# A change to a kernel

A Trainium2 kernel in raw Bass. Each change is traced through the code before it is run; then its result is given, and at the end why.

## The inputs

The reference program's inputs, by name, type and shape:

~~~text
L0_attn_x: float32 [2, 1024, 128]
L0_attn_miu_x: float32 [1, 1, 128]
L0_attn_lambda_: float32 [5, 1, 1, 128]
L0_attn_A_lora: float32 [128, 160]
L0_attn_B_lora: float32 [5, 32, 128]
L0_attn_td_miu: float32 [1, 1, 128]
L0_attn_td_A: float32 [128, 64]
L0_attn_td_B: float32 [64, 128]
L0_attn_u: float32 [2, 64]
L0_attn_Wr: float32 [128, 128]
L0_attn_Wk: float32 [128, 128]
L0_attn_Wv: float32 [128, 128]
L0_attn_Wg: float32 [128, 128]
L0_attn_Wo: float32 [128, 128]
L0_attn_gn_gamma: float32 [128]
L0_attn_gn_beta: float32 [128]
L0_ffn_router_w: float32 [128, 16]
L0_ffn_w1: float32 [16, 128, 256]
L0_ffn_b1: float32 [16, 256]
L0_ffn_w2: float32 [16, 256, 128]
L0_ffn_b2: float32 [16, 128]
L0_c: float32 [2, 128]
L0_wmod: float32 [128, 768]
L1_attn_Wq: float32 [128, 512]
L1_attn_Wk: float32 [128, 512]
L1_attn_Wv: float32 [128, 512]
L1_attn_Wo: float32 [512, 128]
L1_ffn_gate_w: float32 [8, 128]
L1_ffn_w1: float32 [8, 128, 704]
L1_ffn_w2: float32 [8, 704, 128]
L1_ffn_w3: float32 [8, 128, 704]
L1_c: float32 [2, 128]
L1_wmod: float32 [128, 768]
~~~

## The kernel

This version passes the check below. Parts that the changes do not touch are left out, as marked.

~~~python
from contextlib import ExitStack
import numpy as np
import concourse.bass as bass
from concourse import mybir
F32 = mybir.dt.float32
I32 = mybir.dt.int32
U32 = mybir.dt.uint32
ALU = mybir.AluOpType
ACT = mybir.ActivationFunctionType
AX = mybir.AxisListType
P = 128
BATCH, SEQ, C = 2, 1024, 128
# ... lines 13 to 15 left out
RW_HEADS, RW_DIM = 2, 64
LORA = 32
MIXES = 5
TD_RANK = 64
LEAF = 32
GN_EPS = 1e-5 * RW_HEADS
# ... lines 22 to 39 left out
def shape_constants():
# ... lines 41 to 46 left out
    parts["head2"] = (row // RW_DIM == col // RW_DIM)
# ... lines 48 to 51 left out
    s, t = row % LEAF, np.arange(LEAF)[None, :]
# ... lines 53 to 63 left out
    at, cols = {}, 0
    for name, a in parts.items():
        at[name] = (cols, cols + a.shape[1])
        cols += a.shape[1]
    return at, np.concatenate([np.asarray(a, np.float32) for a in parts.values()], axis=1)
CONST_AT, _ = shape_constants()
CONST_COLS = max(b for _, b in CONST_AT.values())
def bass_adaln_stack(nc, t, out):
    ctx = ExitStack()
    with ctx:
        def sb(name, shape, dt=F32):
            return ctx.enter_context(nc.sbuf_tensor(name, shape, dt))
        def sem(name):
            return ctx.enter_context(nc.semaphore(name))
# ... lines 78 to 87 left out
        quad = ctx.enter_context(nc.psum_tensor("quad", [P, 4, 512], F32))
        bank = [quad[:, i, :] for i in range(4)]
        bank.append(None)
        pair = ctx.enter_context(nc.psum_tensor("pair", [P, 1024], F32))
        bank[4] = ctx.enter_context(nc.psum_tensor("bank6", [P, 512], F32))
# ... lines 93 to 100 left out
        t["moe1_acc"] = nc.dram_tensor("moe1_acc", (BATCH * SEQ + P, C), F32, kind="Internal").ap()
# ... lines 102 to 110 left out
        with nc.cleanup_on_exit():
            rwkv_phase(nc, t, const, x_bc, eps_pow, mod_col, mod_row, bank, pair, cst, W0T, s_w0, mv0, rstd0, W1, s_w1, W2,
                       s_w2, sbw[:, 0], h_all, blank, s_fill)
        halves = [pair[:, 0:512], pair[:, 512:1024]]
        with nc.sbuf_tensor("hT_all", [P, TILES, P], F32) as hT_all:
            with nc.cleanup_on_exit():
                expert_phase(nc, t, x_sb, h_all, eps_pow, mod_row, mod_col, bank + halves, cst, hT_all)
            with nc.cleanup_on_exit():
                layer1_phase(nc, t, x_sb, x_bc, eps_pow, sbw[:, 1], mod_row, quad, bank, pair, cst, hT_all, W1, s_w1,
                             W2, s_w2, s_fill, blank, out)
def rwkv_parameters(t):
    return {
        "lamb": ([P, MIXES], t["lambda_cols"]),
# ... lines 124 to 128 left out
        "a_lora": ([P, MIXES * LORA], t["L0_attn_A_lora"]),
        "b_pad": ([P, MIXES, C], t["b_lora_rows"].rearrange("f k n -> k f n")),
# ... lines 131 to 134 left out
def setup_phase(nc, t, const, x_sb, eps_pow, mod_col, mod_row, sbw, bank, cst, W0T, s_w0, mv, rstd,
                blank):
    with ExitStack() as ctx:
        def sb(name, shape, dt=F32):
            return ctx.enter_context(nc.sbuf_tensor(name, shape, dt))
# ... lines 140 to 189 left out
        def _(dve):
# ... lines 191 to 207 left out
            for layer in range(2):
                dve.wait_ge(s_rows, layer + 1)
                rows = bank[1 + layer][:, :].rearrange("p (g b n) -> p g b n", g=2, b=BATCH)
# ... lines 211 to 213 left out
                dve.tensor_scalar(sgn[:, layer], rows, 0.0, 2.0, ALU.is_ge, ALU.mult).then_inc(s_clamp, 1)
# ... lines 215 to 220 left out
                                     in1=absr[:, :, :, :, :].rearrange("p l g b n -> p (l g b n)"),
                                     op0=ALU.add, op1=ALU.mult).then_inc(s_clamp, 1)
            for layer in range(2):
                srows = bank[3 + layer][:, :].rearrange("p (k b n) -> p k b n", k=2, b=BATCH)
                dve.tensor_scalar(sbw[:, layer, 0], srows[:, 0], 0.0, None, ALU.add).then_inc(s_clamp, 1)
                dve.tensor_scalar(sbw[:, layer, 1], srows[:, 1], 1.0, None, ALU.add).then_inc(s_clamp, 1)
            dve.wait_ge(s_clamp, 11)
            dve.wait_ge(s_colv, 4)
        @block.tensor
        def _(pe):
            pe.wait_ge(s_silu, 3)
            pe.wait_ge(s_wmod, 16)
            for layer in range(2):
                for n, part in enumerate((0, 1, 3, 4)):
                    at = (layer * 4 + n) * 2
                    last = pe.matmul(bank[0][:, at:at + 2], wmod[:, layer, part * C:(part + 1) * C],
                                     silu_c[:, layer, :], start=True, stop=True)
            last.then_inc(s_cols, 1)
            for layer in range(2):
                for g, part in enumerate((2, 5)):
                    for b in range(BATCH):
                        at = (g * 2 + b) * C
                        pe.matmul(bank[1 + layer][:, at:at + C], silu_c[:, layer, b:b + 1].to_broadcast([P, P]),
                                  wmod[:, layer, part * C:(part + 1) * C], start=True, stop=True)
                for k, part in enumerate((3, 4)):
                    for b in range(BATCH):
                        at = (k * 2 + b) * C
                        last = pe.matmul(bank[3 + layer][:, at:at + C], silu_c[:, layer, b:b + 1].to_broadcast([P, P]),
                                         wmod[:, layer, part * C:(part + 1) * C], start=True, stop=True)
                last.then_inc(s_rows, 1)
def rwkv_phase(nc, t, const, x_bc, eps_pow, mod_col, mod_row, bank, pair, cst, W0T, s_w0, mv, rstd, W1, s_w1, W2, s_w2, sbw,
               h_all, blank, s_fill):
    with ExitStack() as ctx:
        def sb(name, shape, dt=F32):
            return ctx.enter_context(nc.sbuf_tensor(name, shape, dt))
        def sem(name):
            return nc.alloc_semaphore(name)
        N = BATCH * P
        lamb, miu, td_miu, bonus, gamma, beta = (W0T[n] for n in ("lamb", "miu", "td_miu", "bonus", "gamma", "beta"))
        a_lora, b_pad, td_a, td_b, wT = (W0T[n] for n in ("a_lora", "b_pad", "td_a", "td_b", "wT"))
        xn = sb("xn", [P, BATCH, C])
        hT = sb("hT", [P, BATCH, P + 1])
# ... lines 263 to 269 stand in the diff
        rl1 = [sb(f"rl{m}", [P, N]) for m in range(1, LEVELS + 1)]
        kl1 = [sb(f"kl{m}", [P, N]) for m in range(1, LEVELS + 1)]
        tot1 = [sb(f"tot{m}", [P, N >> m]) for m in range(1, LEVELS + 1)]
        rls = [[sb(f"rl0_{q}", [P, N])] + rl1 for q in range(2)]
        kls = [[sb(f"kl0_{q}", [P, N])] + kl1 for q in range(2)]
        tots = [[sb(f"tot0_{q}", [P, N])] + tot1 for q in range(2)]
        rd = sb("rd", [P, N])
        kd = sb("kd", [P, N])
        vs = [sb(f"v_sb{q}", [P, BATCH, C]) for q in range(2)]
        eg = sb("eg", [P, N])
        gT = sb("gT", [P, N])
        prod = sb("prod", [P, 4, 160])
        leafs = sb("leafs", [P, 4, LEAF])
        att = sb("att", [P, 4, P])
        ktm = sb("ktm", [P, BATCH, P])
        state = sb("state", [P, BATCH, P])
        kv = sb("kv", [P, BATCH, P])
        gst = sb("gst", [P, 4, 6])
        gmv = sb("gmv", [P, 4, 2])
        grs = sb("grs", [P, 4])
        yn = sb("yn", [P, BATCH, C])
        zT = sb("zT", [P, BATCH, P])
        gated = sb("gated", [P, BATCH, C])
        s_zero = sem("s_zero")
        s_xn = sem("s_xn")
        s_xt = sem("s_xt")
        s_ht = sem("s_ht")
        s_dxa = sem("s_dxa")
        s_xm = sem("s_xm")
        s_lora = sem("s_lora")
        s_lh = sem("s_lh")
        s_mix = sem("s_mix")
        s_scaled = sem("s_scaled")
        s_xx = sem("s_xx")
        s_proj = sem("s_proj")
        s_td = sem("s_td")
        s_tw = sem("s_tw")
        s_ew = sem("s_ew")
        s_evac = sem("s_evac")
        s_diag = sem("s_diag")
        s_r = sem("s_r")
        s_k = sem("s_k")
        s_tot = sem("s_tot")
        s_rc = sem("s_rc")
        s_leafmm = sem("s_leafmm")
        s_prod = sem("s_prod")
        s_leaf = sem("s_leaf")
        s_att = sem("s_att")
        s_off = sem("s_off")
        s_ktT = sem("s_ktT")
        s_ktm = sem("s_ktm")
        s_kv = sem("s_kv")
        s_state = sem("s_state")
        s_gn = sem("s_gn")
        s_grs = sem("s_grs")
        s_yn = sem("s_yn")
        s_zt = sem("s_zt")
        s_z = sem("s_z")
        s_zg = sem("s_zg")
        s_o = sem("s_o")
        s_gate = sem("s_gate")
        s_gated = sem("s_gated")
        s_gT = sem("s_gT")
        s_iter = sem("s_iter")
        h_bc = h_all[:, :, :].rearrange("p (b c) n -> p b c n", b=BATCH)
        nst = sb("nst", [P, BATCH, 6])
        nmv = sb("nmv", [P, BATCH, 2])
        nrstd = sb("nrstd", [P, BATCH])
        s_nst, s_nrstd, s_nmod = sem("s_nst"), sem("s_nrstd"), sem("s_nmod")
        block = ctx.enter_context(nc.Block())
        flat = "p b n -> p (b n)"
        lv = [mm for mm in range(LEVELS)]
        def halves(a, m):
# ... lines 343 to 348 stand in the diff
                sp.dma_start(W1[n][:, :], t["L1_attn_W" + n]).then_inc(s_w1, 16)
            sp.dma_start(W1["o"][:, :, :], t["L1_attn_Wo"].rearrange("(j p) n -> p j n", p=P)).then_inc(s_w1, 16)
            w2e = W2[:, :].rearrange("p (e n) -> p e n", e=E1_LIVE)
            for u in range(3):
                a, w = u * 2 * P, min(2 * P, F1 - u * 2 * P)
                for k, n in enumerate(("w1", "w3")):
                    sp.dma_start(w2e[:, :, 2 * a + k * w:2 * a + (k + 1) * w],
                                 t["moe_" + n][:, :, a:a + w].rearrange("e k n -> k e n")).then_inc(s_w2, 16)
            for e in range(E1_LIVE):
                sp.dma_start(w2e[:, e, 2 * F1:2 * F1 + FULL1 * C].rearrange("p (f n) -> p f n", f=FULL1), t["moe_w2"][e, 0:FULL1 * P, :].rearrange("(f p) n -> p f n", p=P))\
                    .then_inc(s_w2, 16)
            sp.dma_start(w2e[0:TAIL1, :, 2 * F1 + FULL1 * C:], t["moe_w2"][:, FULL1 * P:F1, :].rearrange("e p n -> p e n"))\
                .then_inc(s_w2, 16)
            sp.dma_start(t["moe1_slots"].rearrange("(q p) n -> p q n", p=P),
                         blank[:, None, :].to_broadcast([P, SLOTS1 // P, PAY])).then_inc(s_fill, 16)
        LOADS = 16 * len(W0T)
        def start(eng, i):
            if not isinstance(i, int) or i:
                eng.wait_ge(s_state, i * 3)
            eng.wait_ge(s_gT, i + 1)
        def steps(eng, front, step, tail):
            front()
            step(0, 0, True, False)
            for j in range(0, CHUNKS // 2 - 1):
                step(j * 2 + 1, 1, True, True)
                step(j * 2 + 2, 0, True, True)
            step(CHUNKS - 1, 1, False, True)
            for part in tail:
                part(CHUNKS - 1, 1)
        @block.vector
        def _(dve):
            dve.wait_ge(s_w0, LOADS)
            dve.memset(state[:, :, :], 0.0).then_inc(s_zero, 1)
            dve.memset(att[:, :, :], 0.0).then_inc(s_zero, 1)
            dve.memset(hT[:, :, P:P + 1], 0.0).then_inc(s_zero, 1)
            dve.wait_ge(s_zero, 3)
            def norm(n):
                dve.tensor_copy(hT[:, :, 0:1], hT[:, :, P:P + 1]).then_inc(s_xn, 1)
                for b in range(BATCH):
                    dve.tensor_scalar(xn[:, b, :], x_bc[:, b, bass.ds(n, 1), :],
                                      mv[:, bass.ds(n + b * CHUNKS, 1), 0:1], rstd[:, bass.ds(n + b * CHUNKS, 1)],
                                      ALU.subtract, ALU.mult).then_inc(s_xn, 1)
            def lora_input(n):
                dve.wait_ge(s_dxa, n + 1)
                dve.scalar_tensor_tensor(out=xm[:, :, :], in0=dxa[:, :, :], scalar=miu[:, 0:1], in1=hT[:, :, 1:],
# ... lines 394 to 404 stand in the diff
                                         op1=ALU.mult).then_inc(s_gate, 1)
            def front():
                norm(0)
                lora_input(0)
                mix(0)
            y = bank[5][:, 0:N].rearrange("p (u n) -> p u n", u=4)
            def statistics(n, q):
                for u in range(4):
                    dve.bn_stats(gst[:, u, :], y[:, u, :]).then_inc(s_gn, 1)
                dve.wait_ge(s_gn, n * 8 + 4)
                dve.nop(nofuse=True)
                for u in range(4):
                    dve.bn_aggr(gmv[:, u, :], gst[:, u, :]).then_inc(s_gn, 1)
            def normalise(n, q):
                dve.wait_ge(s_grs, n * 2 + 2)
                for u in range(4):
                    dve.tensor_scalar(yn[:, u // 2, (u % 2) * RW_DIM:(u % 2 + 1) * RW_DIM], y[:, u, :], gmv[:, u, 0:1],
                                      grs[:, u:u + 1], ALU.subtract, ALU.mult).then_inc(s_yn, 1)
            def output(n, q):
                dve.wait_ge(s_o, n + 1)
                dve.wait_ge(s_iter, n + 1)
                dve.scalar_tensor_tensor(out=gated[:, :, :], in0=bank[4][:, 0:N].rearrange("p (b n) -> p b n", b=BATCH),
                                         scalar=0.5, in1=mod_row[:, 0, 0], op0=ALU.mult, op1=ALU.mult)\
                    .then_inc(s_gated, 1)
            def moe_input(n, q):
                dve.wait_ge(s_iter, n + 2)
                for b in range(BATCH):
                    dve.bn_stats(nst[:, b, :], x_bc[:, b, bass.ds(n, 1), :]).then_inc(s_nst, 1)
                dve.wait_ge(s_nst, n * 4 + 2)
                dve.nop(nofuse=True)
                for b in range(BATCH):
                    dve.bn_aggr(nmv[:, b, :], nst[:, b, :]).then_inc(s_nst, 1)
                dve.wait_ge(s_nst, n * 4 + 4)
                for b in range(BATCH):
                    dve.scalar_tensor_tensor(out=h_bc[:, b, bass.ds(n, 1), :], in0=x_bc[:, b, bass.ds(n, 1), :],
                                             scalar=nmv[:, b, 0:1], in1=sbw[:, 1, b:b + 1, :], op0=ALU.subtract,
                                             op1=ALU.mult).then_inc(s_nmod, 1)
                dve.wait_ge(s_nrstd, n * 2 + 2)
                dve.wait_ge(s_nmod, n * 4 + 2)
                for b in range(BATCH):
                    hn = h_bc[:, b, bass.ds(n, 1), :]
                    dve.scalar_tensor_tensor(out=hn, in0=hn, scalar=nrstd[:, b:b + 1], in1=sbw[:, 0, b:b + 1, :],
                                             op0=ALU.mult, op1=ALU.add).then_inc(s_nmod, 1)
            def step(i, q, prepare, tail):
                rl, kl, tot = rls[q], kls[q], tots[q]
# ... lines 450 to 454 left out
                rh, kh = halves(rl[0], 0), halves(kl[0], 0)
# ... lines 456 to 459 left out
                for m in lv:
# ... lines 461 to 466 left out
                    dve.tensor_tensor(halves(rl[m + 1], m)[:, :, 1], halves(rl[m], m)[:, :, 1],
# ... lines 468 to 479 left out
                scores = pair[:, :].rearrange("p (u n) -> p u n", u=4)
# ... lines 481 to 484 left out
                dve.tensor_reduce(leafs[:, :, :], prod[:, :, :].rearrange("p u (l n) -> p u n l", n=LEAF), AX.X,
                                  ALU.add).then_inc(s_leaf, 1)
                dve.wait_ge(s_leaf, i + 1)
                for k in range(4):
                    rows = slice(k * LEAF, (k + 1) * LEAF)
                    dve.tensor_copy(att[rows, :, rows], leafs[rows, :, :]).then_inc(s_att, 1)
# ... lines 491 to 501 left out
        def _(pool):
            pool.sem_inc(s_iter, 1)
            def difference(n):
                pool.wait_ge(s_ht, n * 2 + 2)
                pool.wait_ge(s_xn, n * 3 + 1)
                pool.tensor_tensor(dxa[:, :, :], hT[:, :, 0:P], hT[:, :, 1:], ALU.subtract).then_inc(s_dxa, 1)
            def mix(n):
                for f in range(MIXES):
                    pool.wait_ge(s_scaled, n * MIXES + (f + 1))
                    pool.tensor_tensor(xx[:, f], xx[:, f], hT[:, :, 1:], ALU.add).then_inc(s_xx, 1)
# ... lines 512 to 527 left out
                pool.tensor_tensor(x_bc[:, :, bass.ds(n, 1), :], x_bc[:, :, bass.ds(n, 1), :],
                                   gated[:, :, None, :], ALU.add).then_inc(s_iter, 1)
            def moe_deviation(n, q):
                pool.wait_ge(s_nst, n * 4 + 4)
                pool.nop(nofuse=True)
                pool.tensor_scalar(nrstd[:, :], nmv[:, :, 1], LN_EPS, None, ALU.add).then_inc(s_nrstd, 1)
                pool.wait_ge(s_nrstd, n * 2 + 1)
                pool.tensor_tensor(nrstd[:, :], nrstd[:, :], eps_pow[:, 0:BATCH], ALU.pow).then_inc(s_nrstd, 1)
            def step(i, q, prepare, tail):
                kl, tot = kls[q], tots[q]
                start(pool, i)
                for m in lv:
                    if m:
                        pool.wait_ge(s_tot, i * LEVELS + m)
                        pool.wait_ge(s_k, i * LEVELS + m)
                        pool.wait_ge(s_rc, i * 2 * LEVELS + 2 * m)
                    pool.tensor_tensor(halves(kl[m + 1], m)[:, :, 0], halves(kl[m], m)[:, :, 0],
                                       per(tot[m], m)[:, :, 1:2].to_broadcast([P, N >> (m + 1), 1 << m]),
                                       ALU.mult).then_inc(s_k, 1)
                    if prepare and m == 1:
                        difference(i + 1)
                    if tail and m == 0:
                        deviation(i - 1, 1 - q)
                    if tail and m == 2:
                        gated_heads(i - 1, 1 - q)
                if tail:
                    add(i - 1, 1 - q)
                if prepare:
                    mix(i + 1)
                if tail:
                    moe_deviation(i - 1, 1 - q)
            steps(pool, front, step, (deviation, gated_heads, add, moe_deviation))
            pool.wait_ge(s_iter, CHUNKS + 1)
        @block.scalar
        def _(act):
            act.wait_ge(s_w0, LOADS)
            def modulate(n):
                act.wait_ge(s_xt, n + 1)
                act.wait_ge(s_xn, n * 3 + 1)
                for b in range(BATCH):
                    act.activation(hT[:, b, 1:], bank[1][:, b * P:(b + 1) * P], ACT.Identity,
                                   bias=mod_col[:, 0, 0, b:b + 1], scale=mod_col[:, 0, 1, b:b + 1]).then_inc(s_ht, 1)
# ... lines 570 to 576 stand in the diff
            def take_k_v(n, q):
                act.wait_ge(s_proj, n * 3 + 1)
                act.activation(kls[q][0][:, :], bank[2][:, 0:N], ACT.Copy).then_inc(s_evac, 1)
                act.activation(vs[q][:, :, :], bank[2][:, N:2 * N].rearrange("p (b n) -> p b n", b=BATCH),
                               ACT.Copy).then_inc(s_evac, 1)
            def take_decay_r_g(n, q):
                act.wait_ge(s_td, n * 2 + 2)
                act.activation(ew[:, :], bank[1][:, N:2 * N], ACT.Exp, bias=td_miu[:, 0:1]).then_inc(s_ew, 1)
                act.wait_ge(s_ew, n * 2 + 1)
                act.activation(tots[q][0][:, :], ew[:, :], ACT.Exp, scale=-1.0).then_inc(s_ew, 1)
                act.wait_ge(s_proj, n * 3 + 2)
                act.activation(rls[q][0][:, :], bank[3][:, 0:N], ACT.Copy).then_inc(s_evac, 1)
                act.wait_ge(s_proj, n * 3 + 3)
                act.activation(eg[:, :], bank[0][:, N:2 * N], ACT.Tanh, scale=0.5).then_inc(s_gT, 1)
            def front():
                modulate(0)
                lora_tanh(0)
                decay_tanh(0)
                take_k_v(0, 0)
                take_decay_r_g(0, 0)
            def scale_heads(n, q):
                act.wait_ge(s_zt, n + 1)
                act.activation(zT[:, :, :], bank[4][:, N:2 * N].rearrange("p (b n) -> p b n", b=BATCH), ACT.Identity,
                               bias=beta[:, 0:1], scale=gamma[:, 0:1]).then_inc(s_z, 1)
            def step(i, q, prepare, tail):
                rl, kl = rls[q], kls[q]
                start(act, i)
                for m in lv:
                    if m:
                        act.wait_ge(s_r, i * LEVELS + m)
                        act.wait_ge(s_k, i * LEVELS + m)
                        act.wait_ge(s_rc, i * 2 * LEVELS + 2 * m)
                    act.activation(halves(rl[m + 1], m)[:, :, 0], halves(rl[m], m)[:, :, 0],
                                   ACT.Copy).then_inc(s_rc, 1)
                    act.activation(halves(kl[m + 1], m)[:, :, 1], halves(kl[m], m)[:, :, 1],
                                   ACT.Copy).then_inc(s_rc, 1)
                    if prepare and m == 0:
                        modulate(i + 1)
                    if tail and m == 1:
                        scale_heads(i - 1, 1 - q)
                    if prepare and m == 3:
                        lora_tanh(i + 1)
                act.wait_ge(s_ktT, i + 1)
                act.activation(ktm[:, :, :], bank[4][:, 0:N].rearrange("p (b n) -> p b n", b=BATCH),
                               ACT.Copy).then_inc(s_ktm, 1)
                if prepare:
                    decay_tanh(i + 1)
                    take_k_v(i + 1, 1 - q)
                scores = pair[:, :].rearrange("p (u n) -> p u n", u=4)
                act.wait_ge(s_leaf, i + 1)
                act.activation(att[0:64, :, 64:128], scores[0:64, :, 160:224], ACT.Copy).then_inc(s_off, 1)
                act.activation(att[0:32, :, 32:64], scores[0:32, :, 224:256], ACT.Copy).then_inc(s_off, 1)
                act.activation(att[64:96, :, 96:128], scores[64:96, :, 224:256], ACT.Copy).then_inc(s_off, 1)
                if prepare:
                    take_decay_r_g(i + 1, 1 - q)
            steps(act, front, step, (scale_heads,))
        @block.tensor
        def _(pe):
            pe.wait_ge(s_w0, LOADS)
            def transpose_x(n):
                pe.wait_ge(s_xn, n * 3 + 3)
                for b in range(BATCH):
                    last = pe.transpose(bank[1][:, b * P:(b + 1) * P], xn[:, b, :], cst("ident"))
                last.then_inc(s_xt, 1)
# ... lines 641 to 658 stand in the diff
                          stop=True).then_inc(s_td, 1)
                pe.wait_ge(s_xx, n * MIXES + 3)
                pe.matmul(bank[2][:, 0:N], wT[:, 0, :], xx[:, 1].rearrange(flat), start=True, stop=True)
                for b in range(BATCH):
                    last = pe.matmul(bank[2][:, N + b * P:N + (b + 1) * P], xx[:, 2, b, :], wT[:, 1, :], start=True,
                                     stop=True)
                last.then_inc(s_proj, 1)
                pe.wait_ge(s_tw, n + 1)
                pe.matmul(bank[1][:, N:2 * N], td_b[:, :], tw[:, :], start=True, stop=True).then_inc(s_td, 1)
                pe.wait_ge(s_xx, n * MIXES + 4)
                pe.matmul(bank[3][:, 0:N], wT[:, 2, :], xx[:, 3].rearrange(flat), start=True,
                          stop=True).then_inc(s_proj, 1)
                pe.wait_ge(s_xx, n * MIXES + 5)
                pe.matmul(bank[0][:, N:2 * N], wT[:, 3, :], xx[:, 4].rearrange(flat), start=True,
                          stop=True).then_inc(s_proj, 1)
            def front():
                transpose_x(0)
                lora(0)
                mix(0)
                project(0)
            def leaf_scores(slot, k_op, r_op):
                for u in range(4):
                    h, b = u // 2, u % 2
                    rows = slice(h * RW_DIM, (h + 1) * RW_DIM)
                    for k in range(4):
                        cols = slice(b * P + k * LEAF, b * P + (k + 1) * LEAF)
                        pe.matmul(pair[k * LEAF:(k + 1) * LEAF, u * 256 + slot * LEAF:u * 256 + (slot + 1) * LEAF],
                                  k_op[rows, cols], r_op[rows, cols], start=True, stop=True,
                                  tile_position=(h * RW_DIM, k * LEAF))
            def transpose_heads(n, q):
                pe.wait_ge(s_yn, n * 4 + 4)
                for b in range(BATCH):
                    last = pe.transpose(bank[4][:, N + b * P:N + (b + 1) * P], yn[:, b, :], cst("ident"))
                last.then_inc(s_zt, 1)
            def keep_busy(count):
                for _ in range(count):
                    pe.matmul(bank[4][:, 0:N], cst("ident"), const[:, 0:N], start=True, stop=True)
            def output(n, q):
                pe.wait_ge(s_zg, n + 1)
                for b in range(BATCH):
                    last = pe.matmul(bank[4][:, b * P:(b + 1) * P], zT[:, b, :], wT[:, 4, :], start=True, stop=True)
                last.then_inc(s_o, 1)
            def step(i, q, prepare, tail):
                rl, kl, v_sb = rls[q], kls[q], vs[q]
                if tail:
                    keep_busy(5)
                start(pe, i)
                if prepare:
                    transpose_x(i + 1)
                if tail:
                    keep_busy(2)
                pe.wait_ge(s_diag, i * 4 + 4)
                pe.nop(nofuse=True)
                leaf_scores(0, kd, rd)
                for m in (1, 2, 3, 4):
                    pe.wait_ge(s_r, i * LEVELS + m)
                    pe.wait_ge(s_k, i * LEVELS + m)
                    pe.wait_ge(s_rc, i * 2 * LEVELS + 2 * m)
                    pe.nop(nofuse=True)
                    leaf_scores(m, kl[m], rl[m])
                    if tail and m == 1:
                        keep_busy(2)
                        transpose_heads(i - 1, 1 - q)
                    if prepare and m == 2:
                        lora(i + 1)
                    if tail and m == 3:
                        output(i - 1, 1 - q)
                if prepare:
                    mix(i + 1)
                pe.wait_ge(s_r, i * LEVELS + 6)
# ... lines 729 to 745 stand in the diff
                pe.wait_ge(s_rc, i * 2 * LEVELS + 14)
                if tail:
                    pe.wait_ge(s_gated, i)
                for b in range(BATCH):
                    last = pe.transpose(bank[4][:, b * P:(b + 1) * P], kl[7][:, b * P:(b + 1) * P], cst("ident"))
                last.then_inc(s_ktT, 1)
                if prepare:
                    project(i + 1)
                pe.wait_ge(s_att, i * 4 + 4)
                pe.wait_ge(s_off, i * 3 + 3)
                for b in range(BATCH):
                    pe.matmul(bank[5][:, b * P:(b + 1) * P], rl[7][:, b * P:(b + 1) * P], state[:, b, :],
                              start=True, stop=False, skip_group_check=True)
                    for h in range(RW_HEADS):
                        pe.matmul(bank[5][:, b * P + h * RW_DIM:b * P + (h + 1) * RW_DIM], att[:, h * BATCH + b, :],
                                  v_sb[:, b, h * RW_DIM:(h + 1) * RW_DIM], start=False, stop=True,
                                  skip_group_check=True)
                pe.wait_ge(s_ktm, i + 1)
                for b in range(BATCH):
                    last = pe.matmul(bank[5][:, N + b * P:N + (b + 1) * P], ktm[:, b, :], v_sb[:, b, :], start=True,
                                     stop=True, skip_group_check=True)
                last.then_inc(s_kv, 1)
            steps(pe, front, step, (transpose_heads, output))
def expert_phase(nc, t, x_sb, h_all, eps_pow, mod_row, mod_col, bank, cst, hT_all):
    with ExitStack() as ctx:
        def sb(name, shape, dt=F32):
            return ctx.enter_context(nc.sbuf_tensor(name, shape, dt))
        def sem(name):
            return nc.alloc_semaphore(name)
        GROUP = 4
        NG = TILES // GROUP
        DEPTH = len(bank)
        HALF = DEPTH // 2
        ROUNDS = SLOT_TILES // DEPTH
        FILLS = SLOTS * C // (P * 1024)
        router = sb("router", [P, E0])
        zero = sb("zero", [P, 1024])
        st = sb("r_st", [P, TILES, 6])
        mv = sb("r_mv", [P, TILES, 2])
        rstd = sb("r_rstd", [P, TILES])
        hT = [sb(f"r_hT{g}", [P, GROUP, P]) for g in range(NG)]
# ... lines 787 to 821 left out
        s_scaled, s_added, s_nst = sem("e_s_scaled"), sem("e_s_added"), sem("e_s_nst")
# ... lines 823 to 868 left out
        def _(pool):
# ... lines 870 to 882 left out
            for g in range(NG):
                part = slice(g * GROUP, (g + 1) * GROUP)
# ... lines 885 to 911 left out
        def _(dve):
# ... lines 913 to 927 left out
            flat = "p e c -> p (e c)"
            dve.tensor_tensor_scan(incl[:, :, :].rearrange(flat), cst("restart"), oh[:, :, :].rearrange(flat), 0.0,
# ... lines 930 to 982 left out
            for g in range(NG):
# ... lines 984 to 990 left out
                part = slice(g * GROUP, (g + 1) * GROUP)
# ... lines 992 to 1063 left out
def layer1_phase(nc, t, x_sb, x_bc, eps_pow, sbw, mod_row, quad, bank, pair, cst, hT_all, W, s_w1, W2, s_w2, s_fill,
                 blank, out):
    with ExitStack() as ctx:
        def sb(name, shape, dt=F32):
            return ctx.enter_context(nc.sbuf_tensor(name, shape, dt))
# ... lines 1069 to 1073 left out
        D = HL_DIM
# ... lines 1075 to 1087 left out
        proj, token, left, right = pair[:, 0:512], pair[:, 512:1024], bank[4], bank[5]
# ... lines 1089 to 1150 left out
        up, most, rest = bank[0:3], bank[3], pair[:, 0:2 * P]
        turned = pair[:, 512:512 + P]
# ... lines 1153 to 1161 left out
        def live(i, k, d, last=UNITS):
# ... lines 1163 to 1178 left out
        def routed(i, k, at):
            if k % PER != at:
                return None
            m = i + k // PER - (1 if at >= 3 else 2)
            return m if not isinstance(m, int) or m >= 0 else None
        def head(h):
            return slice(h * D, (h + 1) * D)
        WIDTH = (2 * P, 2 * P, F1 - 4 * P)
        @block.tensor
        def _(pe):
# ... lines 1189 to 1202 left out
            def project(i, k):
# ... lines 1204 to 1206 left out
                cols = slice(j * P, (j + 1) * P)
# ... lines 1208 to 1238 left out
            def products(i, k):
# ... lines 1240 to 1242 left out
                if live(i, k, 1):
                    q = unit(i, k, 1)[1]
                    for a in range(2):
                        for h in H:
                            last = pe.matmul(quad[:, h, a * P:(a + 1) * P], qk[q][head(h), 1 - a, :],
                                             qk[q][head(h), a, :], start=True, stop=True, tile_position=(h * D, 0))
                if live(i, k, -1):
                    q = unit(i, k, -1)[1]
                    pe.wait_ge(s_ac, now + 1)
                    for h in H:
                        last = pe.matmul(quad[:, h, 2 * P:3 * P], qk[q][head(h), 0, :], aT[q][head(h), :], start=True,
                                         stop=True, tile_position=(h * D, 0))
                if last is not None:
                    last.then_inc(s_row, 1)
            def from_states(i, k):
# ... lines 1258 to 1263 left out
                if live(i, k, 0):
                    for h in H:
                        pe.matmul(left[head(h), 0:P], states[k][head(h), 2 * D:3 * D], qk[k][head(h), 1, :],
                                  start=True, stop=False, tile_position=(h * D, h * D), skip_group_check=True)
                if live(i, k, -2):
                    q = unit(i, k, -2)[1]
                    for part, of in ((2, aT[q][:, :]), (1, qk[q][:, 0, :])):
                        for h in H:
                            pe.matmul(left[head(h), P:2 * P], states[q][head(h), part * D:(part + 1) * D],
                                      of[head(h), :], start=(part == 2 and not live(i, k, 0)), stop=False,
                                      tile_position=(h * D, h * D), skip_group_check=True)
                if live(i, k, 0):
# ... lines 1276 to 1281 left out
                    for h in H:
                        pe.matmul(right[head(h), 0:P], states[k][head(h), 0:D], qk[k][head(h), 0, :], start=True,
                                  stop=False, tile_position=(h * D, h * D), skip_group_check=True)
# ... lines 1285 to 1292 left out
            def from_chunk(i, k):
                new, old = masked[(k - 1) % 4], masked[(k - 3) % 4]
                if live(i, k, 0):
                    for h in H:
                        last = pe.matmul(left[head(h), 0:P], vt[k][:, head(h)], new[:, h, P:2 * P], start=False,
                                         stop=True, tile_position=(0, h * D), skip_group_check=True)
                if live(i, k, -2):
                    q = unit(i, k, -2)[1]
                    for h in H:
                        pe.matmul(left[head(h), P:2 * P], vt[q][:, head(h)], new[:, h, 2 * P:3 * P], start=False,
                                  stop=False, tile_position=(0, h * D), skip_group_check=True)
                    for h in H:
                        last = pe.matmul(left[head(h), P:2 * P], kg[q][:, 1, head(h)], old[:, h, 0:P], start=False,
                                         stop=True, tile_position=(0, h * D), skip_group_check=True)
# ... lines 1307 to 1311 left out
                if live(i, k, 0):
                    for h in H:
                        last = pe.matmul(right[head(h), 0:P], kg[k][:, 0, head(h)], new[:, h, 0:P], start=False,
                                         stop=True, tile_position=(0, h * D), skip_group_check=True)
                if live(i, k, -2, LAST):
                    q = unit(i, k, -2)[1]
                    for h in H:
                        pe.matmul(right[head(h), P:P + 2 * D], kqt[q][:, 0, head(h)], kg[q][:, :, head(h)],
                                  start=False, stop=True, tile_position=(0, h * D), skip_group_check=True)
                    for h in H:
                        last = pe.matmul(right[head(h), P + 2 * D:P + 3 * D], kqt[q][:, 1, head(h)],
                                         vt[q][:, head(h)], start=False, stop=True, tile_position=(0, h * D),
# ... lines 1324 to 1490 left out
        def _(dve):
# ... lines 1492 to 1565 left out
            def step(i, k):
# ... lines 1567 to 1581 left out
                for at, part in ((3, stats), (4, centre), (5, normalise), (7, logits), (0, top2)):
                    m = routed(i, k, at)
# ... lines 1584 to 1638 left out
            def hidden(i, k, u):
                dve.wait_ge(f_sa, (i * U + k) * 3 + (u + 1))
                at, w = u * 2 * P, WIDTH[u]
                dve.tensor_tensor(hh[k][:, at:at + w], sa[u][:, 0:w], up[u][:, w:2 * w], ALU.mult).then_inc(f_hh, 1)
# ... lines 1643 to 1771 left out
                    .then_inc(f_add, 16)
            for i in range(0, ROUNDS):
                for k in R:
                    select(i, k)
                    scatter(i, k)
            pool.wait_ge(f_add, 16 * TILES1 + 16)
        @block.sync
        def _(sp):
            sp.dma_start(gate[:, :], t["gate_cols"]).then_inc(s_gate, 16)
            rows = t["moe1_acc"][0:BATCH * SEQ, :].rearrange("(b c p) n -> b p c n", b=BATCH, p=P)
            for i in range(0, CHUNKS):
                for b in range(BATCH):
                    sp.wait_ge(s_x, i * BATCH + (b + 1 + BATCH))
                    sp.nop(nofuse=True)
                    sp.dma_start(rows[b][:, bass.ds(i, 1), :], x_bc[:, b, bass.ds(i, 1), :]).then_inc(s_acc, 16)
            sp.wait_ge(s_table, 1)
            def rows_of(i):
                return [sp.value_load(row_of[0:1, bass.ds(i * U + k, 1)], min_val=0, max_val=SLOTS1 - P) for k in R]
            def load(k, row):
                sp.dma_start(xg[k][:, :], t["moe1_slots"][bass.ds(row, P), :]).then_inc(f_x[k], 16)
            ahead = rows_of(0)
            for q in range(2):
                sp.wait_ge(r_sent[q], CHUNKS // 2 * 64)
            for k, row in enumerate(ahead):
                load(k, row)
            for i in range(0, ROUNDS - 1):
                following = rows_of(i + 1)
                for k in R:
                    sp.wait_ge(f_y, i * U + (k + 3))
                    sp.nop(nofuse=True)
                    load(k, following[k])
            sp.wait_ge(f_add, 16 * TILES1 + 16)
            whole = "(q r) n -> q (r n)"
            sp.dma_start(out.rearrange("b s n -> (b s) n").rearrange(whole, q=P),
                         t["moe1_acc"][0:BATCH * SEQ, :].rearrange(whole, q=P)).then_inc(f_out, 16)
            sp.wait_ge(f_out, 16)
def kernel(**inputs):
    import concourse.bacc as _bacc
    from concourse.bass_utils import run_bass_kernel_spmd as _run
    a = {k: np.asarray(v) for k, v in inputs.items()}
    A = {n: a["L0_attn_" + n] for n in ("miu_x", "lambda_", "A_lora", "B_lora", "td_miu", "td_A", "td_B", "u",
                                        "Wr", "Wk", "Wv", "Wg", "Wo", "gn_gamma", "gn_beta")}
# ... lines 1814 to 1820 stand in the diff
        "c_cols": np.stack([a["L0_c"].T, a["L1_c"].T], axis=1),
        "wmod": np.stack([a["L0_wmod"], a["L1_wmod"]]),
        "miu_col": A["miu_x"].reshape(C, 1),
        "lambda_cols": A["lambda_"].reshape(MIXES, C).T,
        "td_miu_col": A["td_miu"].reshape(C, 1),
        "u_col": A["u"].reshape(C, 1),
        "gn_gamma_col": A["gn_gamma"].reshape(C, 1),
        "gn_beta_col": A["gn_beta"].reshape(C, 1),
        "L0_attn_A_lora": A["A_lora"],
        "b_lora_rows": b_rows,
        "L0_attn_td_A": A["td_A"],
        "L0_attn_td_B": A["td_B"],
        "rwkv_wT": np.stack([A[n].T for n in ("Wk", "Wv", "Wr", "Wg", "Wo")]),
    }
    w1, b1, w2 = a["L0_ffn_w1"], a["L0_ffn_b1"], a["L0_ffn_w2"]
    host["experts0"] = np.concatenate([w1, w2.reshape(E0, 2, P, C).transpose(0, 2, 1, 3).reshape(E0, P, 2 * C),
                                       b1.reshape(E0, 2, P).transpose(0, 2, 1), a["L0_ffn_b2"][:, :, None]], axis=2)
    host["L0_ffn_router_w"] = a["L0_ffn_router_w"]
    for n in ("Wq", "Wk", "Wv", "Wo"):
        host["L1_attn_" + n] = a["L1_attn_" + n]
    host["gate_cols"] = a["L1_ffn_gate_w"][:E1_LIVE].T
    for n in ("w1", "w3", "w2"):
        host["moe_" + n] = a["L1_ffn_" + n][:E1_LIVE]
    nc = _bacc.Bacc("TRN2", target_bir_lowering=False, num_devices=1)
    arrays, t = {}, {}
    for name, v in host.items():
        v = np.ascontiguousarray(v)
        arrays[f"in_{name}_dram"] = v
        t[name] = nc.dram_tensor(f"in_{name}_dram", v.shape, mybir.dt.from_np(v.dtype), kind="ExternalInput").ap()
    for name in ("slots_in", "slots_out"):
        t[name] = nc.dram_tensor(name, (SLOTS, C), F32, kind="Internal").ap()
    out = nc.dram_tensor("out_0_dram", (BATCH, SEQ, C), F32, kind="ExternalOutput").ap()
    bass_adaln_stack(nc, t, out)
    r = _run(nc, [arrays], core_ids=[0])
    return r.results[0]["out_0_dram"]
~~~

## The check

Each version is built for the chip and then run in the instruction-level simulator with its race detector on. The run must end, and the outputs must be finite and agree with the reference within bounds. A version can fail by a data race, a semaphore race, a deadlock, NaN or inf, wrong values, a read of memory that it has not written, or a refusal by the build. The simulator fills memory that was never written with NaN and refuses most reads of bytes that still belong to an earlier tile. The race detector takes semaphore waits and drains, with what follows from them, as order. Queue order serves between TensorE's matmuls and transposes, except in the row-tile case below; on another engine it does not order a compute instruction's write after an earlier compute instruction's read, whatever the distance. It also counts as data races, when nothing orders them, two engines on one PSUM bank and 32-partition quadrant, reads included; two matmuls from different row tiles of one tiling mode into one bank and quadrant; and two Pool instructions in which different Q7 cores both read or both write the same 16 partitions, the cores being counted from each operand's start partition. A wait on an engine's compute instruction covers its earlier compute instructions. Most reads of SBUF or PSUM bytes last written under another tensor's name are refused, padding included.

## Change 1, to the kernel above

~~~diff
--- before.py
+++ after.py
@@ -263,7 +263,7 @@
         dxa = sb("dxa", [P, BATCH, P])
         xm = sb("xm", [P, BATCH, P])
         lh = sb("lh", [P, N])
-        lh4 = sb("lh4", [LORA, N])
+        lh4 = sb("lh4", [P, N])
         xx = sb("xx", [P, MIXES, BATCH, P])
         tw = sb("tw", [TD_RANK, N])
         ew = sb("ew", [P, N])
@@ -343,6 +343,9 @@
             return a[:, :].rearrange("p (k h e) -> p k h e", h=2, e=1 << m)
         def per(a, m):
             return a[:, :].rearrange("p (k h) -> p k h", h=2)
+        def mixed(f):
+            at = N if f == 3 else 0
+            return bank[(1, 2, 3, 0, 0)[f]][:, at:at + N]
         @block.sync
         def _(sp):
             for n in "qkv":
@@ -394,11 +397,9 @@
                                          op0=ALU.mult, op1=ALU.add).then_inc(s_xm, 1)
             def mix(n):
                 for f in range(MIXES):
-                    if f % 2 == 0:
-                        dve.wait_ge(s_mix, n * 3 + (f // 2 + 1))
-                    at = N if f == 4 else f % 2 * N
-                    src = bank[(2, 3, 0)[f // 2]][:, at:at + N].rearrange("p (b n) -> p b n", b=BATCH)
-                    dve.scalar_tensor_tensor(out=xx[:, f], in0=src, scalar=lamb[:, f:f + 1], in1=dxa[:, :, :],
+                    if f == 0:
+                        dve.wait_ge(s_mix, n + 1)
+                    dve.scalar_tensor_tensor(out=xx[:, f], in0=mixed(f).rearrange("p (b n) -> p b n", b=BATCH), scalar=lamb[:, f:f + 1], in1=dxa[:, :, :],
                                              op0=ALU.add, op1=ALU.mult).then_inc(s_scaled, 1)
             def gate(n):
                 dve.scalar_tensor_tensor(out=gT[:, :], in0=eg[:, :], scalar=1.0, in1=bank[0][:, N:2 * N], op0=ALU.add,
@@ -570,7 +571,8 @@
             def lora_tanh(n):
                 act.wait_ge(s_lora, n + 1)
                 act.activation(lh[:, :], bank[1][:, 0:N], ACT.Tanh).then_inc(s_lh, 1)
-                act.activation(lh4[:, :], bank[1][0:LORA, N:2 * N], ACT.Tanh).then_inc(s_lh, 1)
+                rows = slice(3 * LORA, 4 * LORA)
+                act.activation(lh4[rows, :], bank[1][rows, N:2 * N], ACT.Tanh).then_inc(s_lh, 1)
             def decay_tanh(n):
                 act.wait_ge(s_td, n * 2 + 1)
                 act.activation(tw[:, :], bank[1][0:TD_RANK, 0:N], ACT.Tanh).then_inc(s_tw, 1)
@@ -641,18 +643,19 @@
             def lora(n):
                 pe.wait_ge(s_xm, n + 1)
                 pe.matmul(bank[1][:, 0:N], a_lora[:, 0:P], xm[:, :, :].rearrange(flat), start=True, stop=True)
-                pe.matmul(bank[1][0:LORA, N:2 * N], a_lora[:, P:P + LORA], xm[:, :, :].rearrange(flat),
-                          start=True, stop=True).then_inc(s_lora, 1)
+                pe.matmul(bank[1][3 * LORA:4 * LORA, N:2 * N], a_lora[:, P:P + LORA], xm[:, :, :].rearrange(flat),
+                          start=True, stop=True, tile_position=(0, 3 * LORA)).then_inc(s_lora, 1)
             def mix(n):
                 pe.wait_ge(s_lh, n * 2 + 2)
-                for f in range(4):
-                    mm = pe.matmul(bank[2 + f // 2][:, f % 2 * N:(f % 2 + 1) * N], b_pad[:, f, :], lh[:, :],
-                                   start=True, stop=True)
-                    if f % 2:
-                        mm.then_inc(s_mix, 1)
                 if not isinstance(n, int) or n:
                     pe.wait_ge(s_gate, n)
-                pe.matmul(bank[0][:, N:2 * N], b_pad[0:LORA, 4, :], lh4[:, :], start=True, stop=True).then_inc(s_mix, 1)
+                for f in range(4):
+                    rows = slice(f * LORA, (f + 1) * LORA)
+                    pe.matmul(mixed(f), b_pad[rows, f, :], lh[rows, :], start=True, stop=True,
+                              tile_position=(f * LORA, 0))
+                rows = slice(3 * LORA, 4 * LORA)
+                pe.matmul(mixed(4), b_pad[rows, 4, :], lh4[rows, :], start=True, stop=True,
+                          tile_position=(3 * LORA, 0)).then_inc(s_mix, 1)
             def project(n):
                 pe.wait_ge(s_xx, n * MIXES + 1)
                 pe.matmul(bank[1][0:TD_RANK, 0:N], td_a[:, :], xx[:, 0].rearrange(flat), start=True,
@@ -729,17 +732,20 @@
                 pe.wait_ge(s_k, i * LEVELS + 6)
                 pe.wait_ge(s_rc, i * 2 * LEVELS + 12)
                 pe.nop(nofuse=True)
-                for u in range(4):
-                    h, b = u // 2, u % 2
-                    rows = slice(h * RW_DIM, (h + 1) * RW_DIM)
+                for b in range(BATCH):
                     for k in (0, 2):
                         s0 = b * P + k * LEAF
-                        pe.matmul(pair[k * LEAF:(k + 1) * LEAF, u * 256 + 224:u * 256 + 256],
-                                  kl[5][rows, s0:s0 + LEAF], rl[5][rows, s0 + LEAF:s0 + 2 * LEAF], start=True,
-                                  stop=True, tile_position=(h * RW_DIM, k * LEAF))
-                    last = pe.matmul(pair[0:64, u * 256 + 160:u * 256 + 224], kl[6][rows, b * P:b * P + 64],
-                                     rl[6][rows, b * P + 64:b * P + 128], start=True, stop=True,
-                                     tile_position=(h * RW_DIM, 0))
+                        for h in range(RW_HEADS):
+                            rows, at = slice(h * RW_DIM, (h + 1) * RW_DIM), (h * BATCH + b) * 256
+                            pe.matmul(pair[k * LEAF:(k + 1) * LEAF, at + 224:at + 256],
+                                      kl[5][rows, s0:s0 + LEAF], rl[5][rows, s0 + LEAF:s0 + 2 * LEAF], start=True,
+                                      stop=True, tile_position=(h * RW_DIM, k * LEAF))
+                for b in range(BATCH):
+                    for h in range(RW_HEADS):
+                        rows, at = slice(h * RW_DIM, (h + 1) * RW_DIM), (h * BATCH + b) * 256
+                        last = pe.matmul(pair[0:64, at + 160:at + 224], kl[6][rows, b * P:b * P + 64],
+                                         rl[6][rows, b * P + 64:b * P + 128], start=True, stop=True,
+                                         tile_position=(h * RW_DIM, 0))
                 last.then_inc(s_leafmm, 1)
                 pe.wait_ge(s_k, i * LEVELS + 7)
                 pe.wait_ge(s_r, i * LEVELS + 7)
@@ -1814,7 +1820,7 @@
     b_rows = np.zeros((MIXES, P, C), np.float32)
     for f in range(4):
         b_rows[f, f * LORA:(f + 1) * LORA] = A["B_lora"][f]
-    b_rows[4, 0:LORA] = A["B_lora"][4]
+    b_rows[4, 3 * LORA:4 * LORA] = A["B_lora"][4]
     host = {
         "const": shape_constants()[1],
         "L0_attn_x": a["L0_attn_x"],
~~~

### Trace

**Step 1. The hunks in order.**
- `lh4` goes from `[LORA, N]` to `[P, N]`.
- New helper `mixed(f)`: banks 1, 2, 3, 0, 0 at column 0, except f=3 at N.
- DVE `mix`: one wait, `s_mix >= n + 1`; reads `mixed(f)`.
- ACT `lora_tanh`: reads `bank[1][96:128, N:2N]`, writes `lh4[96:128]`.
- PE `lora`: second matmul goes to partitions 96:128, tile (0, 96).
- PE `mix`: gate wait moved to the front, five K=32 matmuls, one increment.
- Score matmuls of levels 5 and 6 on `pair` are reordered.
- Host: `b_rows[4]` is placed at rows 96:128.

**Step 2. Space and operand values.** N = 256, so `lh4` costs 1024 bytes in each partition. A short tile reserves its bytes on all 128 partitions anyway, so nothing grows. Are all contraction rows right? `lh` rows f*32..f*32+31 hold tanh of LoRA f, since `a_lora[:, 0:P]` yields 128 output partitions. `b_rows[f, f*LORA:(f+1)*LORA]` sits on those rows. The former K=128 product only added zero rows. For f=4, `a_lora[:, 128:160]` lands on partitions 96:128, `lh4[96:128]` takes it, and `b_pad[96:128, 4, :]` matches the host edit. Rows 0:96 of `lh4` are unwritten, and `lh4[rows, :]` never touches them.

**Step 3. Legality of the tiles.** Mix f uses start partitions 0, 32, 64, 96 for both operands with `tile_position=(f * LORA, 0)` and output from partition 0. The Trainium skill (TensorE, tile position) asks that the row follow the SBUF start and the column the PSUM start, at 0/32/64/96. Both agree. The lora matmul has K=128 from partition 0, M=32 and output from partition 96, with (0, 96), which also agrees. The ACT read and write both start at 96 and cover 32 partitions. One output is 256 fp32, half a bank.

**Step 4. Row tiles against banks in `mix`.** f=0 is row tile 0 into bank 1, f=1 tile 32 into bank 2, f=2 tile 64 into bank 3, f=3 tile 96 into bank 0 (256:512), and f=4 tile 96 into bank 0 (0:256). Does any bank take two row tiles? Only bank 0 gets two matmuls, both from row tile 96. Within this function no bank is shared across row tiles.

**Step 5. Earlier writers and readers of those banks.** Take n = 1, issued in PE step 0.
- Bank 1: lora(1) wrote 0:N and the strip; ACT reads both, and its second read gives `s_lh` = 4. PE waits `n * 2 + 2` = 4, so f=0 overwrites after both reads.
- Banks 2 and 3: `project(0)` wrote them. ACT copies them in `take_k_v(0, 0)` and `take_decay_r_g(0, 0)`, all before the Tanh that gives `s_gT` = 1. PE `start` waits `s_gT >= 1`, which covers the earlier ACT instructions.
- Bank 0, N:2N: Tanh is covered by `s_gT`; `gate(0)` is covered by `pe.wait_ge(s_gate, n)` with n = 1, now ahead of every matmul. The other half's f=4 write follows the same wait.

For n = 0 there is no gate wait, and no gate has run either; the setup kernel's blocks ended before. For n = 4, in step 3, the values are `s_lh` 10, `s_gT` 4 and `s_gate` 4: the same pattern. The last prepare, n = CHUNKS-1 = 7, asks 16, 7 and 7.

**Step 6. Can the earlier gate wait deadlock?** Before the change, DVE `mix(n)` at f=4 needed the matmul behind `s_gate >= n`. `gate` is not called inside the printed `mix`, so `gate(n-1)` must precede DVE `mix(n)` in the passing code. The call itself is in left-out lines. The four matmuls now held back feed only `s_mix`, whose only printed waiter is DVE `mix`. Gate therefore needs nothing that PE is holding back, and no cycle forms.

**Step 7. DVE reads after one wait.** `s_mix` gains 1 per n, on the f=4 matmul. Does it cover f=0..3, of which f=0..2 are on other row tiles? The skill's TensorE page states that MATMULs start and end in program order, across tiles included, so one increment on the last is sound. Wait values run 1, 2, ..., 8, with increments 1 each, one incrementer: no ambiguity.

**Step 8. What overwrites the mix banks while DVE reads?** DVE reads bank 1 (f=0), 2, 3, 0, 0.
- `td_a` writes `bank[1][0:64, 0:N]` after `s_xx >= n*5+1`. Pool gives that after `s_scaled >= n*5+1`, hence after DVE's f=0 read. DVE has then left bank 1.
- Bank 2 is written after `s_xx >= n*5+3`; f=1 is read.
- `td_b` writes bank 1 after `s_tw`; DVE is elsewhere.
- Bank 3 is written after +4; its reader is f=2.
- Bank 0 N:2N is written after +5; f=3 and f=4 are both done. With the old order only the last entry mattered, and with the new order both bank-0 reads still fall under +5.

ACT on bank 1 is the new neighbour of DVE there. `lora_tanh` ended before the mix matmuls, and `decay_tanh` waits for `s_td`, downstream of the f=0 read. No two engines meet on bank 1.

**Step 9. SBUF reuse.** `lh4` is rewritten for n+1 after `s_lora` n+2, incremented behind PE's `mix(n)`, which read it. `xx[:, f]` is rewritten after `s_mix` n+1, behind PE's `project(n-1)`. Both are ordered.

**Step 10. lora's strip.** Both lora matmuls contract all 128 rows, so there is one row tile and only the column tile differs. The strip in columns N:2N meets ACT's Exp read of the previous chunk, which precedes `s_gT`, awaited by `start`. Every matmul here has start=True, so cleared written-bits spoil no accumulation.

**Step 11. Score reorder.** `at = (h * BATCH + b) * 256` gives 0, 256 for h=0 and 512, 768 for h=1. It equals the old u*256. `pair` is two banks split at column 512, so row tile 0 stays in one and row tile 64 in the other. For b=0, k=0 the two neighbours write columns 224:256 and 736:768: different banks. Level 6 writes 160:224 and 672:736, again split by h. Leaf slots 0..4 end at 160, so nothing overlaps. `last` is b=1, h=1, and it increments `s_leafmm` once per step, as before; completion in program order covers the rest.

**Step 12. Neighbours of `mix` on PE.** Before it stand leaf scores in `pair` and `output` in bank 4; after it come scores in `pair`, transposes in bank 4, then `project`. Row-tiled and full matmuls meet in banks 0 to 3 only through the waits of steps 5 and 8.

**Step 13. Weighing.** No fault was found. The riskiest new access is the f=0 mix matmul into `bank[1][:, 0:N]`, a bank shared with ACT, closed by `pe.wait_ge(s_lh, n * 2 + 2)` on one side and `pe.wait_ge(s_xx, n * MIXES + 1)` on the other. What remains uncertain is a use of `s_mix` or bank 0 in left-out lines. The forecast is that the version passes.

Verdict before the run: it passes the check (chance of passing: 92 in 100).

### Result

The version passed the check.

## Why change 1 passed

A near version failed with a data race:

~~~text
PsumBankConflict: PSUM bank conflict (core 0): DVE READ(quad) and the earlier PE WRITE(quad) both use PSUM bank 0, partitions 0-31, and nothing orders them: the earlier instruction is PE instruction #33 and engine DVE is only synchronized with PE instructions through #32.
Prior Instruction I-1970 :  PE Matmult out=[dt.float32@quad_set:[[2048, 128], [1, 256]]] in=[dt.float32@lh4_set+24576:[[256, 32], [1, 256]], dt.float32@b_pad_set+61952:[[640, 32], [1, 128]]] start_tensor_calc=True stop_tensor_calc=True tile_size=(32, 128) tile_position=(96, 0)  update:S[s_mix]++1
[cut]
~~~

From that version to this one:

~~~diff
--- before.py
+++ after.py
@@ -398,6 +398,6 @@
             def mix(n):
                 for f in range(MIXES):
-                    if f in (0, 4):
-                        dve.wait_ge(s_mix, n * 2 + f // 4 + 1)
+                    if f == 0:
+                        dve.wait_ge(s_mix, n + 1)
                     dve.scalar_tensor_tensor(out=xx[:, f], in0=mixed(f).rearrange("p (b n) -> p b n", b=BATCH), scalar=lamb[:, f:f + 1], in1=dxa[:, :, :],
                                              op0=ALU.add, op1=ALU.mult).then_inc(s_scaled, 1)
@@ -652,7 +652,6 @@
                 for f in range(4):
                     rows = slice(f * LORA, (f + 1) * LORA)
-                    last = pe.matmul(mixed(f), b_pad[rows, f, :], lh[rows, :], start=True, stop=True,
-                                     tile_position=(f * LORA, 0))
-                last.then_inc(s_mix, 1)
+                    pe.matmul(mixed(f), b_pad[rows, f, :], lh[rows, :], start=True, stop=True,
+                              tile_position=(f * LORA, 0))
                 rows = slice(3 * LORA, 4 * LORA)
                 pe.matmul(mixed(4), b_pad[rows, 4, :], lh4[rows, :], start=True, stop=True,
~~~

The weak place is bank 0. `mixed(3)` and `mixed(4)` are its two halves, so DVE must not read one while PE writes the other.

The near version put an increment of `s_mix` behind the f=3 matmul and another behind f=4. DVE waited for `n * 2 + 1` at f=0 and for the second increment only at f=4. At f=3 it could therefore read bank 0 while the f=4 matmul was still writing it. The message names I-1970, with `lh4_set` as input and `update:S[s_mix]++1`. That is the f=4 matmul, PE instruction #33, while DVE was synchronized only through #32. The DVE instruction is not printed; it is likely the f=3 read.

In this version the only increment sits on the f=4 matmul, and DVE takes `dve.wait_ge(s_mix, n + 1)` at f=0. TensorE matmuls complete in program order, by the Trainium skill's TensorE page, so all five writes precede all five reads.

The deciding rule is that two engines on one PSUM bank and 32-partition quadrant need an order even at disjoint columns. It comes from the message and from the skill's PSUM page. Before the next writes, `pe.wait_ge(s_xx, n * MIXES + 5)` and `pe.wait_ge(s_gate, n)` guard the half at N.

On a chip. No chip run of this version is shown, and a pass in the simulator leaves that open.

The trace in hindsight. The forecast was right. Step 7 decided it: one increment on the f=4 matmul, one wait, and completion in program order across row tiles. The trace never put the near version's question, an f=3 read beside an f=4 write in bank 0. Step 4 looked at that bank for row tiles only, and step 13 named bank 1 as the riskiest access, though the near fault lies in bank 0. Step 6 did not see the unprinted `gate` call but placed it soundly: the version before passed, and there DVE's wait at f=4 in `mix(n)` already needed `gate(n-1)`. Step 5 rested on the end of the setup phase, whose Block and call are unprinted. The pass settles the doubt about a deadlock and about hidden uses of `s_mix` or bank 0, in the simulator only.

To carry over. When several matmul results are packed into one PSUM bank and 32-partition quadrant and read by another engine, check that the wait before a read there covers every matmul into it that does not itself wait for that read, even where the columns differ.
